# A change to a kernel

A Trainium2 kernel in raw Bass. Each change is traced through the code before it is run; then its result is given, and at the end why.

## The inputs

From the reference program:

~~~python
kernel_name = 'mk_gnn_resnorm_d4_gnn_r16_b4ee9a'
~~~

The reference program's inputs, by name, type and shape:

~~~text
x: float32 [6250, 128]
src: int32 [200000]
dst: int32 [200000]
edge_attr_3: float32 [200000, 3]
edge_weight1: float32 [200000, 1]
L0_gnn_t_emb: float32 [128]
L0_gnn_g1: float32 [128]
L0_gnn_bn1: float32 [128]
L0_gnn_W1: float32 [128, 128]
L0_gnn_b1: float32 [128]
L0_gnn_Wt1: float32 [128, 128]
L0_gnn_bt1: float32 [128]
L0_gnn_g2: float32 [128]
L0_gnn_bn2: float32 [128]
L0_gnn_W2: float32 [128, 128]
L0_gnn_b2: float32 [128]
L0_gnn_Wt2: float32 [128, 128]
L0_gnn_bt2: float32 [128]
L1_gnn_W: float32 [128, 128]
L1_gnn_att_src: float32 [4, 32]
L1_gnn_att_dst: float32 [4, 32]
L1_gnn_bias: float32 [128]
L2_gnn_Wq: float32 [128, 128]
L2_gnn_bq: float32 [128]
L2_gnn_Wk: float32 [128, 128]
L2_gnn_bk: float32 [128]
L2_gnn_Wv: float32 [128, 128]
L2_gnn_bv: float32 [128]
L2_gnn_We1: float32 [128, 1]
L2_gnn_be1: float32 [128]
L2_gnn_We2: float32 [8, 128]
L2_gnn_be2: float32 [8]
L2_gnn_Wo: float32 [128, 128]
L2_gnn_bo: float32 [128]
L2_gnn_ln_g: float32 [128]
L2_gnn_ln_b: float32 [128]
L3_gnn_W_msg: float32 [256, 128]
L3_gnn_b_msg: float32 [128]
L3_gnn_W_upd: float32 [256, 128]
L3_gnn_b_upd: float32 [128]
~~~

## The kernel

This version passes the check below. Parts that the changes do not touch are left out, as marked.

~~~python
import itertools
import math
from contextlib import ExitStack
import concourse.bass as bass
from concourse import mybir
F32 = mybir.dt.float32
BF16 = mybir.dt.bfloat16
F16 = mybir.dt.float16
I32 = mybir.dt.int32
ALU = mybir.AluOpType
ACT = mybir.ActivationFunctionType
AX = mybir.AxisListType
P = 128
# ... lines 14 to 22 left out
EP = P
EC = 1568
LAST = E - (EP - 1) * EC
# ... lines 26 to 34 left out
QUARTER = BODY // 4
QUARTERS = BODY // QUARTER
GB = BODY // G
MAX_RING = 4
SUM_RING = 4
NG = -(-((E + NB * (GE - 1)) // GE) // GB) * GB
T = NG * G
# ... lines 42 to 47 stand in the diff
TAIL = 112
TURNS = EC // ROUND_COLUMNS
QJ = 31
Q = QJ * P
SIDE = 8
SUB = 2 * SIDE
CELL_TURNS = Q // (2 * SUB)
# ... lines 55 to 59 left out
PAD = 200.0
AHEAD = 256
LATE = T // 4 - AHEAD
BATCH = 4
BATCHES = NG // BATCH
WIDTH = BATCH * G
STRIPS = 8
# ... lines 67 to 72 left out
assert NB % BC == 0 and 0 < LAST <= EC and EC % (2 * BODY) == 0 and T % P == 0
assert E + NB * (GE - 1) + EP * EC - E <= P * TD
# ... lines 75 to 83 left out
def copy(dve, out, rows):
    return dve.tensor_scalar(out, rows, 1.0, None, ALU.mult)
class Link:
    def __init__(self, sem):
        self.sem, self.base, self.n, self.turn, self.per = sem, 0, 0, 0, 0
    def loop(self, turn, per):
        self.base += self.n
        self.turn, self.per, self.n = turn, per, 0
    def end(self, turns):
        assert self.n == self.per, (self.n, self.per)
        self.base += turns * self.per
        self.turn, self.per, self.n = 0, 0, 0
    def __call__(self, eng, ins):
        ins.then_inc(self.sem, 1)
        self.n += 1
        eng.wait_ge(self.sem, self.turn * self.per + self.base + self.n)
class Bufs:
    pass
def allocate(nc, ctx, a, out):
    k = Bufs()
    k.a, k.out = a, out
    def sb(name, shape, dt=F32):
        return ctx.enter_context(nc.sbuf_tensor(name, shape, dt))
    def dram(name, shape):
        return nc.dram_tensor(name, shape, F32, kind="Internal").ap()
    numbers = itertools.count()
    k.phase_sems = []
    def phase_sem(name):
# ... lines 112 to 118 stand in the diff
    k.addr_dram = nc.dram_tensor("cell_addr", (QJ + 1, P), I32, kind="Internal").ap()
    k.cells_dram = dram("cells", ((NP + P) * NB, P))
    k.loc_rows_dram = nc.dram_tensor("loc_rows", (T, P), BF16, kind="Internal").ap()
    k.bias_dram = dram("bias", (P, T * H2))
    k.tab_h_dram = dram("tab_h", (NP, A1))
    k.tab_kv_dram = dram("tab_kv", (NP, 2 * C))
    k.value_rows_dram = dram("value_rows", (P, T * C))
    k.head_rows_dram = dram("head_rows", (P, T * A1))
# ... lines 127 to 129 left out
    k.row = sb("row", [P, 1])
# ... lines 131 to 147 left out
    k.acc = sb("acc", [P, NB * A2])
# ... lines 149 to 154 left out
    k.idx = sb("idx", [P, T], I32)
    k.loc = sb("loc", [P, T + G])
    k.cut = sb("cut", [P, T])
    k.block_of = {"dst": sb("block_dst", [1, NG + 1], I32), "src": sb("block_src", [1, NG + 1], I32)}
    k.big = sb("big", [P, T * H2])
    sizes = (BODY * A2, BODY * P, 2 * G * P, 4 * G * C)
    room = sb("room", [P, sum(sizes)])
    ends = [sum(sizes[:m + 1]) for m in range(4)]
    k.gat = room[:, 0:ends[0]].rearrange("p (m c) -> p m c", c=A2)
    k.oneh = room[:, ends[0]:ends[1]].rearrange("p (m c) -> p m c", c=P)
    k.hot_t = room[:, ends[1]:ends[2]].rearrange("p (m c) -> p m c", c=G * P)
    k.wk = room[:, ends[2]:ends[3]]
    k.chunk_room = room
# ... lines 168 to 170 left out
    half = WIDTH * P // 2
    at = BATCH * WIDTH * (A1 + P)
    spots = [at + r * half for r in range(3)] + [STRIPS * MAX_STRIP + BODY * A1]
    k.places = [k.big[:, spot:spot + half].bitcast(BF16) for spot in spots]
    at = 2 * WIDTH * P + NB * 12 + 5 * WIDTH * H1
    k.loc_pair = room[:, at:at + T // 2].bitcast(BF16)
    k.loc_tile = room[:, 0:T // 2].bitcast(BF16)
    at = 2 * WIDTH * P
    k.near = room[:, at:at + NB * 12].bitcast(BF16).rearrange("p (b f q) -> p b f q", f=2 * H1, q=3)
    k.rows = k.big[:, 0:BATCH * WIDTH * A1].rearrange("p (m c) -> p m c", c=A1)
    k.hots = k.big[:, BATCH * WIDTH * A1:BATCH * WIDTH * (A1 + P)].rearrange("p (m c) -> p m c", c=P)
    k.stage = k.big[:, STRIPS * MAX_STRIP:STRIPS * MAX_STRIP + BODY * A1].rearrange("p (m c) -> p m c", c=A1)
# ... lines 183 to 192 left out
    k.temb = sb("temb", [P, 1])
    k.be1 = sb("be1", [P, 1])
    k.we1 = sb("we1", [P, 1])
    k.we2 = sb("we2", [H2, P])
    k.we2t = sb("we2t", [P, H2])
    k.src_rec = k.big[0:EP, 0:4 * EC].rearrange("p (t f) -> p t f", f=4)
    k.dhi, k.mask, k.cell_key = (k.big[0:EP, i * EC:(i + 1) * EC] for i in range(4, 7))
# ... lines 200 to 206 stand in the diff
    hh = k.h[:, :, :].rearrange("p b c -> p (b c)")
# ... lines 208 to 213 stand in the diff
    k.cell_flag = hh[:, EC:EC + Q + P]
    k.cell_dst = xx[:, 2 * EC:2 * EC + Q // 2].bitcast(BF16)
    k.cell_src = room[:, 0:Q // 2].bitcast(BF16)
    spots = [room[:, Q // 2 + m * HOT:Q // 2 + (m + 1) * HOT] for m in range(3)]
    spots.append(xx[:, 2 * EC + Q // 2:2 * EC + Q // 2 + HOT])
    spots = [spot.bitcast(BF16).rearrange("p (o c i) -> p o c i", o=8, i=2) for spot in spots]
    k.cell_hot = ((spots[0], spots[1]), (spots[2], spots[3]))
    k.cell_rows = k.big[:, 2 * T:2 * T + QJ * 2 * P].rearrange("p (j c) -> p j c", c=2 * P)
# ... lines 222 to 225 left out
    k.strips = [k.big[:, m * HALF_NP:(m + 1) * HALF_NP] for m in range(4)]
    k.total = k.big[:, 0:NB * C]
    k.message_strips = k.strips[2:4] + [room[:, 0:HALF_NP]]
    k.message_total = k.big[:, NB * C:2 * NB * C]
    k.raw_s, k.raw_d = k.acc[0:EP, 0:EC].bitcast(I32), k.acc[0:EP, EC:2 * EC].bitcast(I32)
    k.shifted = k.acc[0:EP, 2 * EC:3 * EC].bitcast(I32)
    k.scan, k.posf = k.acc[0:EP, 3 * EC:4 * EC], k.acc[0:EP, 0:EC]
# ... lines 233 to 238 left out
def load_phase(nc, k):
    a = k.a
    loaded, iotas, filled, zero_done, padded = (k.sem(n) for n in (
        "loaded", "iotas", "filled", "zero_done", "padded"))
    link = Link(k.sem("const_step"))
    pattern = k.h[:, :, :].rearrange("p b c -> p (b c)")
    with nc.Block() as block:
        @block.sync
        def _(sp):
            count = [0]
            def load(dst, src):
                sp.dma_start(dst, src).then_inc(loaded, 16)
                count[0] += 16
            w = a["edge_weight1"].rearrange("e o -> (e o)")
            full = (EP - 1) * EC
            def load_rows(dst, src, lo, up):
                load(dst[lo:up, :], src[lo * EC:up * EC].rearrange("(p c) -> p c", c=EC))
            for dst, src in ((k.raw_s, a["src"]), (k.raw_d, a["dst"]), (k.w_f, w)):
                load_rows(dst, src, 0, 96)
            sp.wait_ge(padded, 3)
            for dst, src in ((k.raw_s, a["src"]), (k.raw_d, a["dst"]), (k.w_f, w)):
                load_rows(dst, src, 96, EP - 1)
                load(dst[EP - 1:EP, 0:LAST], src[full:E].rearrange("(o c) -> o c", o=1))
# ... lines 262 to 267 left out
                load(k.v[n][:, :], a[n].partition_broadcast(P))
            for n in ATTS:
                load(k.v[n][:, :], a[n].rearrange("h c -> (h c)").partition_broadcast(P))
            load(k.be2[:, :], a["L2_gnn_be2"].partition_broadcast(P))
            load(k.temb[:, :], a["L0_gnn_t_emb"].rearrange("(c o) -> c o", o=1))
            load(k.be1[:, :], a["L2_gnn_be1"].rearrange("(c o) -> c o", o=1))
            load(k.we1[:, :], a["L2_gnn_We1"])
            load(k.we2[:, :], a["L2_gnn_We2"])
# ... lines 276 to 290 stand in the diff
            pool.iota(k.idx[:, 0:NG], pattern=[[1, NG]], base=0, channel_multiplier=0).then_inc(iotas, 1)
            pool.iota(k.row_i[:, :], pattern=[[1, 1]], base=0, channel_multiplier=1).then_inc(iotas, 1)
        @block.vector
        def _(dve):
            half = TD // 2
# ... lines 296 to 306 stand in the diff
            link(dve, dve.tensor_copy(k.ramp[:, :], k.ramp_i[:, :]))
            link(dve, dve.tensor_copy(k.row[:, :], k.row_i[:, :]))
            dve.tensor_scalar(k.ident[:, :], k.ramp[:, :], k.row[:, 0:1], None, ALU.is_equal)
            dve.tensor_scalar(k.ident_bf[:, :], k.ramp[:, :], k.row[:, 0:1], None, ALU.is_equal)
            dve.tensor_scalar(k.ident_half[:, :], k.ramp[:, :], k.row[:, 0:1], None, ALU.is_equal)
            dve.tensor_scalar(k.lower[:, :], k.ramp[:, :], k.row[:, 0:1], None, ALU.is_lt)
            dve.tensor_copy(k.ramp_pair[:, :, 0], k.ramp[:, :])
            dve.tensor_copy(k.ramp_pair[:, :, 1], k.ramp[:, :])
            dve.tensor_scalar(k.below[:, :], k.ramp[:, :], k.row[:, 0:1], None, ALU.is_gt)
            dve.tensor_scalar(k.upto[:, :], k.ramp[:, :], k.row[:, 0:1], None, ALU.is_ge).then_inc(k.const, 1)
def fields_phase(nc, k):
    link = Link(k.sem("field_step"))
    with nc.Block() as block:
        @block.vector
        def _(dve):
            dve.tensor_copy(k.src_rec[:, :, 2], k.w_f)
            dve.memset(k.src_rec[:, :, 3], 0.0)
# ... lines 324 to 328 left out
            link(dve, dve.tensor_scalar(k.mask, k.dhi, float(NB), PAD, ALU.is_ge, ALU.mult))
            link(dve, dve.tensor_tensor(k.dst_rec[:, :, 1], k.shifted, k.mask, ALU.add))
            dve.tensor_scalar(k.src_rec[:, :, 0], k.raw_d, float(NP - 1), None, ALU.min)
            dve.tensor_scalar(k.dst_rec[:, :, 0], k.raw_s, float(NP - 1), None, ALU.min)
# ... lines 333 to 335 left out
            link(dve, dve.tensor_scalar(k.mask, k.shi_bf, float(NB), PAD, ALU.is_ge, ALU.mult))
            dve.tensor_tensor(k.src_rec[:, :, 1], k.shifted, k.mask, ALU.add)
# ... lines 338 to 340 left out
def pairs(row):
    return row.rearrange("p (o i) -> p o i", i=2)
def one_hots(dve, k, out, row, width, first=0):
    ramp = k.ramp_pair[:, 0:width, :].unsqueeze(1).to_broadcast([P, 8, width, 2])
    return dve.tensor_tensor(out[:, :, first:first + width, :], ramp, pairs(row).unsqueeze(2).to_broadcast([P, 8, width, 2]),
# ... lines 346 to 349 left out
def count_phase(nc, k):
# ... lines 351 to 354 left out
    link = Link(k.sem("count_step"))
# ... lines 356 to 373 left out
    before, shift = k.tmp[0:NB1, 192:192 + NB1], k.cell_shift[0:NB1, :]
    count, base = k.cell_count[0:NB1, :], k.cell_base[0:NB1, :]
    with nc.Block() as block:
        @block.vector
        def _(dve):
# ... lines 379 to 418 left out
            dve.tensor_scalar(past, k.loc[0:NB, 0:NG], end, None, ALU.is_ge).then_inc(compared, 1)
            link(dve, dve.tensor_copy(dst_end, prefix[0:NB, 2:3]))
            dve.tensor_scalar(dst_past, k.loc[0:NB, 0:NG], dst_end, None, ALU.is_ge).then_inc(dst_compared, 1)
            for which, done, bank in (("src", tabled, 4), ("dst", dst_tabled, 6)):
                dve.wait_ge(done, 1)
                table = k.block_of[which]
# ... lines 425 to 462 left out
class Stream:
    def __init__(self, k):
# ... lines 465 to 469 left out
        self.link = Link(k.sem("stream_step"))
        self.shifted, self.framed = k.sem("stream_shifted"), k.sem("stream_framed")
        size = NB1 * 8
        room = k.chunk_room
        hots = [room[:, m * size:(m + 1) * size].bitcast(BF16).rearrange("p (o c i) -> p o c i", o=8, i=2)
                for m in range(4)]
        self.hot_s, self.hot_d = hots[0:2], hots[2:4]
        room = room[:, 4 * size:]
        self.turn_sb = [room[0:NB1, m * 512:(m + 1) * 512] for m in range(2)]
        room = room[:, 1024:]
        self.tables = [room[0:NB1, m * P:m * P + 2 * NB1] for m in range(2)]
        room = room[:, 2 * P:]
        self.earlier = room[:, 0:4 * P]
        room = room[:, 4 * P:]
        self.matches = []
        for u in range(4):
            self.matches.append(room[:, 0:(u + 1) * P // 2].bitcast(BF16))
            room = room[:, (u + 1) * P // 2:]
        self.chosen = room[:, 0:8 * NB1].rearrange("p (f u c) -> p f u c", f=2, u=4)
        room = room[:, 8 * NB1:]
        take = lambda m: room[:, m * 32:(m + 1) * 32].rearrange("p (s t) -> p s t", s=2)
# ... lines 491 to 493 left out
        self.slots = k.h[:, :, :].rearrange("p b c -> p (b c)")[0:EP, 0:2 * EC].bitcast(I32)\
# ... lines 495 to 498 left out
    def vector(self, dve):
        k, link = self.k, self.link
# ... lines 501 to 504 left out
        def body(i, r, first, last):
            for g in range(QUADS):
                quad = i * QUADS + g
                dve.wait_ge(self.spread, quad + 1)
                for u in range(4):
                    m = g * 4 + u
                    ins = dve.scalar_tensor_tensor(
# ... lines 512 to 514 left out
                ins.then_inc(self.ranked, 1)
# ... lines 516 to 521 left out
                for f in range(2):
                    look = self.look_bank[g % 2][:, :].rearrange("p (o i c) -> p o i c", o=2, i=2)
                    hot = self.hot_d[r][:, 2 * g:2 * g + 2, :, :].rearrange("p o c i -> p o i c")
                    ins = dve.tensor_tensor(self.chosen[:, f, :, :].rearrange("p (o i) c -> p o i c", o=2),
                                            look[:, :, :, f * NB1:(f + 1) * NB1], hot, ALU.mult)
                ins.then_inc(self.chosen_of, 1)
# ... lines 528 to 539 left out
            dve.scalar_tensor_tensor(self.slots[:, :, bass.ds(i * ROUND_COLUMNS, ROUND_COLUMNS)], self.low_f, float(TD),
# ... lines 541 to 556 left out
    def tensor(self, pe):
# ... lines 558 to 575 left out
        def body(i, r, first, last):
            for g in range(QUADS):
                quad = i * QUADS + g
                pe.wait_ge(self.table_copied, quad + 1)
                for m in range(g * 4, g * 4 + 4):
                    ins = pe.matmul(self.table, column(self.hot_s[r], m, NB1), column(self.hot_d[r], m, NB1),
                                    start=False, stop=False, skip_group_check=True)
                ins.then_inc(self.added, 1)
# ... lines 584 to 593 left out
                for u in range(4):
                    ins = pe.matmul(self.look_bank[g % 2][:, u * P:u * P + 2 * NB1],
                                    self.turn_sb[g % 2][:, u * P:(u + 1) * P], self.tables[g % 2],
                                    start=True, stop=True)
                ins.then_inc(self.looked, 1)
# ... lines 599 to 632 left out
class Incidence:
    def __init__(self, nc, k):
# ... lines 635 to 637 left out
        self.link = Link(k.sem("incidence_step"))
        self.loads = [(b * 2, min(2, QJ - b * 2)) for b in range(-(-QJ // 2))]
        self.of_row = k.acc[0:NB, 0:Q]
        acc = k.acc[:, Q:]
        self.table = acc[0:NB, 0:5 * NB]
        acc = acc[:, 256:]
        self.past = acc[0:NB, 0:QC]
        acc = acc[:, 512:]
        self.work = [acc[0:NB, m * 64:m * 64 + NB] for m in range(6)]
        acc = acc[:, 384:]
        self.products = acc[:, 0:2 * 5 * NB]
        acc = acc[:, 512:]
        self.below, self.hot = (acc[:, m * 2 * NB:(m + 1) * 2 * NB].rearrange("p (j d) -> p j d", d=NB)
                                for m in range(2))
        acc = acc[:, 4 * NB:]
        self.which = acc[:, 0:2]
        self.found = acc[:, 2:2 + 5 * (QJ + 1)].rearrange("p (j f) -> p j f", f=5)
        acc = acc[:, 256:]
        self.number, self.valid, self.last, self.value, self.first, self.apart = (
            acc[:, m * 32:m * 32 + QJ] for m in range(6))
        acc = acc[:, 192:]
        self.low, self.up, self.scale, self.spare_i, self.spare, self.spare_1, self.back, self.sign, self.stride, \
# ... lines 660 to 663 left out
    def vector(self, dve):
        k, link = self.k, self.link
# ... lines 666 to 685 left out
        link(dve, dve.tensor_scalar(self.scale, k.row[0:NB, 0:1], float(NP), 1.0, ALU.mult, ALU.add))
# ... lines 687 to 707 left out
        for b, (j, n) in enumerate(self.loads):
            dve.wait_ge(self.chosen, b + 1)
            rows = k.psum[b % 8][:, 0:n * 5 * NB].rearrange("p (j f d) -> p j f d", f=5, d=NB)
            below, hot, which = self.below[:, 0:n, :], self.hot[:, 0:n, :], self.which[:, 0:n]
            products = self.products[:, 0:n * 5 * NB].rearrange("p (j f d) -> p j f d", f=5, d=NB)
            link(dve, dve.tensor_tensor(below, rows[:, :, 0, :], self.number[:, j:j + n].unsqueeze(2)
                                        .to_broadcast([P, n, NB]), ALU.is_le))
            link(dve, dve.tensor_reduce(which, below, AX.X, ALU.add))
            link(dve, dve.tensor_tensor(hot, k.ramp[:, 0:NB].unsqueeze(1).to_broadcast([P, n, NB]),
                                        which.unsqueeze(2).to_broadcast([P, n, NB]), ALU.is_equal))
            link(dve, dve.tensor_tensor(products, rows, hot.unsqueeze(2).to_broadcast([P, n, 5, NB]), ALU.mult))
# ... lines 719 to 738 left out
        link(dve, dve.tensor_copy(self.spare, self.spare_i))
        link(dve, dve.tensor_scalar(self.spare, self.spare, float(NB * NP), None, ALU.add))
        link(dve, dve.tensor_scalar(self.spare_1, self.spare, 1.0, None, ALU.add))
        link(dve, dve.tensor_scalar(self.value, found[4], self.spare_1, None, ALU.subtract))
        link(dve, dve.tensor_tensor(self.value, self.value, self.last, ALU.mult))
        dve.tensor_scalar(k.inc_addr[:, 0:QJ], self.value, self.spare, None, ALU.add).then_inc(self.addressed, 1)
# ... lines 745 to 757 left out
    def gpsimd(self, pool):
        order = self.of_row.bitcast(I32).rearrange("p (i m) -> p i m", m=SUB)
        pool.iota(order[:, :, 0:SIDE], pattern=[[SIDE, Q // SUB], [1, SIDE]], base=0, channel_multiplier=0)\
            .then_inc(self.numbered, 1)
        pool.iota(order[:, :, SIDE:SUB], pattern=[[-SIDE, Q // SUB], [-1, SIDE]], base=Q - 1, channel_multiplier=0)\
            .then_inc(self.numbered, 1)
    def sync(self, sp):
        k = self.k
        stored = k.sem("incidence_stored")
        sp.wait_ge(self.addressed, 1)
        with self.nc.allow_non_contiguous_dma(reason="one integer per incidence"):
            sp.dma_start(k.addr_dram.rearrange("j p -> p j"), k.inc_addr[:, :]).then_inc(stored, 16)
        sp.wait_ge(stored, 16)
class Scatter:
    SETS = 3
    def __init__(self, k, key):
# ... lines 774 to 780 stand in the diff
            if slotted and t % ROUND_COLUMNS == 0:
                pool.wait_ge(slotted, t // ROUND_COLUMNS + 1)
            if extra and t == lo + 4 * ROUND_COLUMNS:
                extra(pool)
            turn, r = divmod((t - lo) // HALF, self.SETS)
            if (t - lo) % HALF == 0 and turn:
# ... lines 787 to 793 stand in the diff
    turned = k.sem("we2_turned")
    scatter, head, stream, incidence = Scatter(k, "src"), Scatter(k, "dst"), Stream(k), Incidence(nc, k)
    with nc.Block() as block:
        @block.gpsimd
        def _(pool):
            incidence.gpsimd(pool)
            scatter.gpsimd(pool, 0, EC, slotted=stream.slotted)
            head.gpsimd(pool, 0, HEAD)
# ... lines 802 to 819 left out
def second_scatter_phase(nc, k):
    scatter = Scatter(k, "dst")
    loaded, turned, copied, rowed, halved, sined, taken = (k.sem("cut_" + s) for s in (
        "loaded", "turned", "copied", "rowed", "halved", "sined", "taken"))
# ... lines 824 to 830 left out
    link = Link(k.sem("cut_step"))
    rec = k.acc[:, 0:T * 4].rearrange("p (t f) -> p t f", f=4)
    w, hh = k.big[:, 0:T], k.big[:, T:2 * T]
# ... lines 834 to 836 left out
    hid = k.idx[:, 0:2 * W * P].bitcast(F32).rearrange("p (r c) -> p r c", r=2)
    mix = (k.psum[4], k.psum[5])
    cell_bank = ((k.psum[0], k.psum[1]), (k.psum[6], k.psum[7]))
    rows = [k.chunk_room[:, m * 3 * P:(m + 1) * 3 * P] for m in range(4)]
# ... lines 841 to 851 left out
    with nc.Block() as block:
        @block.gpsimd
        def _(pool):
# ... lines 855 to 860 left out
            scatter.gpsimd(pool, HEAD, EC - TAIL, extra=cell_rows)
        @block.sync
        def _(sp):
            sp.dma_start(rec, k.by_src_dram.rearrange("(p t) f -> p t f", p=P)[:, 0:T, :]).then_inc(loaded, 16)
            for m in range(T // P):
                sp.wait_ge(copied, m + 1)
                sp.dma_start(k.inc_rows_dram[m * P:(m + 1) * P, :], rows[m % 4][:, 0:2 * P]).then_inc(rowed, 16)
                sp.dma_start(k.w_rows_dram[m * P:(m + 1) * P, :], rows[m % 4][:, 2 * P:3 * P]).then_inc(rowed, 16)
# ... lines 869 to 902 left out
        def _(pe):
            pe.wait_ge(loaded, 16)
            for m in range(T // P):
                if m >= 2:
                    pe.wait_ge(copied, m - 1)
                for u, f in enumerate((0, 1, 2)):
                    last = pe.transpose(k.psum[m % 2][:, u * P:(u + 1) * P], rec[:, m * P:(m + 1) * P, f], k.ident[:, :])
                last.then_inc(turned, 1)
            pe.wait_ge(copied, T // P)
# ... lines 912 to 967 left out
        def _(act):
# ... lines 969 to 984 left out
            def keep_bias(j, n):
                act.wait_ge(mixed, j * (2 * U) + n + 1)
                act.activation(k.big[:, bass.ds((j * (2 * U) + n) * (W * H2), W * H2)], mix[n % 2][:, 0:W * H2],
# ... lines 988 to 1009 left out
        def _(dve):
            dve.tensor_copy(k.tail_rec, k.dst_rec[:, EC - TAIL:EC, :])
            dve.tensor_copy(k.tail_pos, k.pos["dst"][:, EC - TAIL:EC])
            dve.wait_ge(loaded, 16)
            for m in range(T // P):
# ... lines 1015 to 1017 left out
                dve.tensor_copy(rows[m % 4], k.psum[m % 2][:, 0:3 * P]).then_inc(copied, 1)
            link(dve, dve.tensor_scalar(w, rec[:, :, 2], 0.5 / CUTOFF, None, ALU.mult))
# ... lines 1020 to 1025 left out
            neg = k.loc[:, 0:T]
            link(dve, dve.tensor_scalar(neg, rec[:, :, 1], float(P), NEG, ALU.is_ge, ALU.mult))
            dve.wait_ge(sined, 1)
            link(dve, dve.tensor_scalar(w, w, 0.5, 0.5, ALU.mult, ALU.add))
            link(dve, dve.scalar_tensor_tensor(k.cut[:, :], rec[:, :, 2], CUTOFF, w, ALU.is_lt, ALU.mult))
            dve.wait_ge(copied, T // P)
# ... lines 1032 to 1068 left out
            lg = k.big[:, :].rearrange("p (t h) -> p t h", h=H2)
            link(dve, dve.tensor_tensor(lg, lg, neg.unsqueeze(2).to_broadcast([P, T, H2]), ALU.add))
            dve.tensor_tensor(lg, lg, k.be2[:, :].unsqueeze(1).to_broadcast([P, T, H2]), ALU.add)
def prepare_phase(nc, k):
    turned, copied, summed, spread, plus_one, rooted = (k.sem("prep_" + n) for n in (
        "turned", "copied", "summed", "spread", "plus_one", "rooted"))
    link = Link(k.sem("prep_step"))
# ... lines 1076 to 1081 left out
    with nc.Block() as block:
        @block.sync
        def _(sp):
            sp.dma_start(k.x[:, 0:NB - 1, :], k.a["x"][0:(NB - 1) * P, :].rearrange("(b p) c -> p b c", p=P))\
                .then_inc(x_loaded, 16)
            sp.dma_start(k.bias_dram, k.big[:, :]).then_inc(spilled, 16)
# ... lines 1088 to 1113 left out
        def _(dve):
# ... lines 1115 to 1123 left out
            link(dve, dve.reciprocal(k.dinv[:, :], k.dinv[:, :]))
            dve.wait_ge(summed, 1)
            for m, (b, bt) in enumerate((("L0_gnn_b1", "L0_gnn_bt1"), ("L0_gnn_b2", "L0_gnn_bt2"))):
                link(dve, dve.tensor_tensor(k.v[b][:, :], k.v[b][:, :], k.v[bt][:, :], ALU.add))
                link(dve, dve.tensor_tensor(k.v[b][:, :], k.v[b][:, :], k.psum[2][:, m * C:(m + 1) * C],
                                            ALU.add))
            dve.wait_ge(msg_joined, 1)
# ... lines 1131 to 1152 stand in the diff
    for m in range(z * QUARTER, (z + 1) * QUARTER):
        gather_column(k, pool, m)
def gather_column(k, pool, m):
    pool.indirect_dma_start(
        k.stage[:, m % BODY, :], None, k.tab_h_dram,
        bass.IndirectOffsetOnAxis(k.idx[:, m:m + 1], axis=0)).then_inc(k.gathered[m % BODY], 16)
def store_quad(k, sp, kept, z):
# ... lines 1160 to 1164 left out
def maximum_phase(nc, k):
    n = "gat_max_"
    loaded = [k.sem(f"{n}loaded{r}") for r in range(STRIPS)]
# ... lines 1168 to 1170 left out
    link = Link(k.sem(n + "step"))
    cells = k.cells_dram.rearrange("(s p d) c -> s p (d c)", p=P, d=NB)
    strips = [k.big[:, r * MAX_STRIP:(r + 1) * MAX_STRIP] for r in range(STRIPS)]
# ... lines 1174 to 1179 left out
    with nc.Block() as block:
# ... lines 1181 to 1192 left out
        def _(act):
            def load(m):
                c, src = steps[m]
                lo, blocks = spans[c]
                act.dma_start(strips[m % STRIPS][:, 0:blocks * P], cells[src, :, lo * P:(lo + blocks) * P])\
                    .then_inc(loaded[m % STRIPS], 16)
            load(0)
            rows = k.tab_h_dram.rearrange("(b p) c -> p b c", p=P)
            with nc.allow_non_contiguous_dma(reason="four floats beside each row"):
                act.dma_start(rows[:, :, 0:C], k.h[:, :, :]).then_inc(tabled, 16)
                act.dma_start(rows[:, :, C:A1], k.asrc[:, :, :]).then_inc(tabled, 16)
# ... lines 1204 to 1217 left out
        def _(pe):
            for u, (lo, count) in enumerate(turns):
                for m in range(lo, lo + count):
                    ins = pe.transpose(k.psum[u][:, (m - lo) * P:(m - lo + 1) * P], k.loc[:, m * P:(m + 1) * P],
                                       k.ident[:, :])
                ins.then_inc(flipped, 1)
            pe.wait_ge(rowed, len(turns))
            for q, (c, h, b, width) in enumerate(folds):
# ... lines 1226 to 1229 left out
                for u in range(width):
                    ins = pe.transpose(k.psum[q % 8][:, u * P:(u + 1) * P], tops[h][:, (b + u) * P:(b + u + 1) * P],
                                       k.ident[:, :])
                ins.then_inc(turned, 1)
        @block.vector
        def _(dve):
            for m, (c, src) in enumerate(steps):
                lo, blocks = spans[c]
                dve.wait_ge(loaded[m % STRIPS], 16 * (m // STRIPS + 1))
                strip = strips[m % STRIPS][:, 0:blocks * P]
                for h in range(H1):
                    mine = tops[h][:, 0:blocks * P]
                    if src == 0:
                        ins = dve.tensor_scalar(mine, strip, k.small_asrc[:, src, h:h + 1], None, ALU.min)
                    else:
                        dve.wait_ge(taken, (m - 1) * H1 + h + 1)
                        ins = dve.scalar_tensor_tensor(mine, strip, k.small_asrc[:, src, h:h + 1], mine,
                                                       ALU.min, ALU.max)
                    ins.then_inc(taken, 1)
# ... lines 1249 to 1259 left out
def weighted_phase(nc, k):
# ... lines 1261 to 1264 left out
    loaded = [k.sem(f"gat_loaded{r}") for r in range(BATCH)]
    kept = [k.sem(f"gat_kept{q}") for q in range(QUARTERS)]
    blocks = k.block_of["dst"]
    near = k.near[:, :, :, :].rearrange("p b f q -> p (b f q)")
    half = WIDTH * P // 2
    hot_t = [k.chunk_room[:, r * half:(r + 1) * half].bitcast(BF16) for r in range(2)]
    mark = [k.chunk_room[:, (2 + r) * half:(3 + r) * half].bitcast(BF16) for r in range(2)]
# ... lines 1272 to 1294 left out
    def slots(r):
# ... lines 1296 to 1299 left out
    with nc.Block() as block:
# ... lines 1301 to 1305 left out
        def _(sp):
# ... lines 1307 to 1314 left out
            for b in range(BATCHES):
# ... lines 1316 to 1320 left out
                sp.dma_start(k.rows[:, slots(b), :], k.head_rows_dram[:, b * WIDTH * A1:(b + 1) * WIDTH * A1]
                             .rearrange("p (m c) -> p m c", c=A1)).then_inc(loaded[b % BATCH], 16)
# ... lines 1323 to 1328 left out
        def _(act):
            def step(i, r, has):
                if has(2):
                    b = i * BATCH + (r - 2)
                    act.wait_ge(scored, b + 1)
                    act.activation(k.rows[:, slots(r - 2), C:A1], z[r % 2], ACT.Exp).then_inc(weighed, 1)
                if has(0):
# ... lines 1336 to 1338 left out
                    act.activation(k.hots[:, slots(r), :].rearrange("p (o i) c -> p o i c", i=2),
# ... lines 1340 to 1343 left out
        def _(pe):
            def step(i, r, has):
                if has(4):
# ... lines 1347 to 1349 left out
                    for u in range(BATCH):
                        pe.wait_ge(added, b * BATCH + u + 1)
                        for t in range(G):
                            m = slots(r).start + u * G + t
                            ins = pe.matmul(agg[u][:, 0:A1], k.hots[:, m, :], k.rows[:, m, :],
                                            start=(t == 0), stop=(t == G - 1))
                        ins.then_inc(matched, 1)
                if has(1):
# ... lines 1358 to 1361 left out
                    for t in range(WIDTH):
                        ins = pe.matmul(vb[(r - 1) % 2][:, t * look:(t + 1) * look], hot_t[(r - 1) % 2][:, t * P:(t + 1) * P],
                                        near[:, bass.ds(numbers[t // G] * look, look)], start=True, stop=True)
                    ins.then_inc(looked, 1)
            steps(pe, step)
        @block.vector
        def _(dve):
            def step(i, r, has):
# ... lines 1370 to 1377 left out
                if has(0):
# ... lines 1379 to 1381 left out
                    dve.tensor_scalar(hot_t[r % 2], places[r], k.row[:, 0:1], None, ALU.is_equal).then_inc(crossed, 1)
                    wait(dve, hot, b - 1)
                    hots = mark[r % 2].rearrange("p (o c i) -> p o c i", c=P, i=2)
                    pair = k.loc_pair[:, bass.ds(b * WIDTH, WIDTH)].rearrange("p (o i) -> p o i", i=2)
# ... lines 1386 to 1388 left out
                if has(3):
                    b = i * BATCH + (r - 3)
                    dve.wait_ge(weighed, b + 1)
                    rows = k.rows[:, slots(r - 3), 0:C].rearrange("p t (h c) -> p t h c", h=H1)
                    wts = k.rows[:, slots(r - 3), C:A1].unsqueeze(3).to_broadcast([P, WIDTH, H1, D1])
                    dve.tensor_tensor(rows, rows, wts, ALU.mult).then_inc(ready, 1)
                add(0)
                if has(2):
# ... lines 1397 to 1402 left out
                    dve.wait_ge(loaded[(r - 2) % BATCH], (i + (r - 2) // BATCH) * 16 + 16)
                    wait(dve, scored, b)
                    dve.tensor_tensor(sums, k.rows[:, slots(r - 2), C:A1], values[:, :, 0:H1], ALU.add)\
# ... lines 1406 to 1422 left out
def gather_phase(nc, k, name, rows, strips, total, scatter_tail=False):
    n = name + "_"
    ring = len(strips)
    loaded = [k.sem(f"{n}loaded{r}") for r in range(ring)]
# ... lines 1427 to 1429 left out
    steps = [(half, src) for half in range(2) for src in range(NB)]
    mine_a, mine_v = range(0, 4), range(4, BANKS)
    quads = [(b, min(4, NB - b)) for b in range(0, NB, 4)]
    def drain(half, b):
        return k.acc[:, half * HALF_NP + b * WID:half * HALF_NP + (b + 1) * WID], k.psum[b][:, 0:WID]
    with nc.Block() as block:
        if scatter_tail:
# ... lines 1437 to 1443 stand in the diff
            for m, (half, src) in enumerate(steps):
                if m >= ring:
                    sp.wait_ge(summed, (m - ring + 1) * BANKS)
                sp.dma_start(strips[m % ring], cells[src, :, half * HALF_NP:(half + 1) * HALF_NP])\
                    .then_inc(loaded[m % ring], 16)
        @block.tensor
        def _(pe):
            for m, (half, src) in enumerate(steps):
                pe.wait_ge(loaded[m % ring], 16 * (m // ring + 1))
                for b in range(BANKS):
                    if half and src == 0:
# ... lines 1455 to 1458 left out
                    pe.matmul(k.psum[b][:, 0:WID], rows[:, src, :], strips[m % ring][:, b * WID:(b + 1) * WID],
# ... lines 1460 to 1470 left out
        def _(act):
            for half in range(2):
                for b in mine_a:
                    act.wait_ge(summed, (half * NB + NB - 1) * BANKS + b + 1)
                    to, frm = drain(half, b)
# ... lines 1476 to 1482 left out
        def _(dve):
            for half in range(2):
                for b in mine_v:
                    dve.wait_ge(summed, (half * NB + NB - 1) * BANKS + b + 1)
                    to, frm = drain(half, b)
# ... lines 1488 to 1492 left out
class Chunk:
    def __init__(self, nc, k, name):
        self.nc, self.k, self.name = nc, k, name
        self.link = Link(k.sem(name + "_step"))
        self.rows_ready, self.turned, self.copied, self.product, self.asked, self.given, self.to_store, \
            self.stored = (k.sem(f"{name}_{s}") for s in (
                "rows_ready", "turned", "copied", "product", "asked", "given", "to_store", "stored"))
        self.room = k.sem(name + "_room")
        f = k.chunk_room
        w = BC * C
        parts = [f[:, m * w:(m + 1) * w].rearrange("p (b c) -> p b c", c=C) for m in range(6)]
        self.ys, self.ss, self.yt, self.o = parts[0:2], parts[2:4], parts[4], parts[5]
# ... lines 1505 to 1507 left out
    def ask(self, dve, i, n, per):
        dve.wait_ge(self.given, i * per + n)
    def norm(self, dve, i, n, per, src, dst):
        k, link, st = self.k, self.link, self.k.st
# ... lines 1512 to 1519 left out
        self.ask(dve, i, n, per)
        link(dve, dve.reciprocal(st[:, :, 10], st[:, :, 9]))
        for b in range(BC):
            last = dve.tensor_scalar(dst[:, b, :], src[:, b, :], st[:, b, 6:7], st[:, b, 10:11],
# ... lines 1524 to 1529 left out
def by_heads(rows, heads):
    return rows.rearrange("p b (h d) -> p b h d", h=heads)
def halves():
    return ((0, 0, 4), (1, 4, BC))
def dense_phase(nc, k, name, before, after, mats, jobs, stores=()):
    c = Chunk(nc, k, name)
    link = c.link
    with nc.Block() as block:
        @block.vector
        def _(dve):
            def first_half(i):
                c.select(i)
                if stores and i >= 2:
                    dve.wait_ge(c.room, i)
# ... lines 1544 to 1555 left out
        def _(act):
            for i in range(NCH):
                c.select(i)
                for n, job in enumerate(jobs):
                    if job == "turn":
# ... lines 1561 to 1566 left out
                        last.then_inc(c.copied, 1)
# ... lines 1568 to 1572 left out
        def _(pe):
            for i in range(NCH):
# ... lines 1575 to 1581 left out
                pe.wait_ge(c.copied, i + 1)
# ... lines 1583 to 1590 left out
        if stores:
            @block.sync
            def _(sp):
                sp.sem_inc(c.room, 1)
                for i in range(NCH):
                    c.select(i)
                    sp.wait_ge(c.to_store, i + 1)
                    for table, rows in stores:
                        sp.dma_start(table.rearrange("(b p) c -> p b c", p=P)[:, bass.ds(i * BC, BC), :], rows(c))\
                            .then_inc(c.stored, 16)
                    sp.wait_ge(c.stored, i * (16 * len(stores)) + 16 * len(stores))
                    sp.sem_inc(c.room, 1)
# ... lines 1603 to 1610 left out
        link = c.link
# ... lines 1612 to 1614 left out
    before.links = 5
# ... lines 1616 to 1618 left out
        link = c.link
        inv = k.dinv[:, bass.ds(i * BC, BC)].unsqueeze(2).to_broadcast([P, BC, C])
        link(dve, dve.tensor_tensor(by_blocks(k.h, i), product(k, 0), inv, ALU.mult))
    after.links = 1
    return after
def gcn_sum(k, c, dve, i, bias):
    link = c.link
    inv = k.dinv[:, bass.ds(i * BC, BC)].unsqueeze(2).to_broadcast([P, BC, C])
    acc = k.total[:, bass.ds(i * (BC * C), BC * C)].rearrange("p (b c) -> p b c", c=C)
# ... lines 1628 to 1633 left out
        link = c.link
# ... lines 1635 to 1638 left out
    before.links = 7
# ... lines 1640 to 1642 left out
        link = c.link
# ... lines 1644 to 1649 left out
    before.links = 8
    def after(c, dve, i):
        link = c.link
# ... lines 1653 to 1658 left out
    after.links = 5
# ... lines 1660 to 1662 left out
    link = Link(k.sem(name + "_step"))
# ... lines 1664 to 1705 left out
def leaky(dve, link, out, rows, tmp):
    link(dve, dve.tensor_scalar(tmp, rows, 0.2, None, ALU.mult))
    link(dve, dve.tensor_tensor(out, rows, tmp, ALU.max))
def gat_maximum_phase(nc, k):
    asked, given = k.sem("self_asked"), k.sem("self_given")
    link = Link(k.sem("self_step"))
# ... lines 1712 to 1735 left out
def stage_gat_out(k):
# ... lines 1737 to 1739 left out
        link = c.link
        acc = k.acc[:, bass.ds(i * (BC * A1), BC * A1)].rearrange("p (b c) -> p b c", c=A1)
# ... lines 1742 to 1757 left out
    before.links = 11
    def after(c, dve, i):
        link = c.link
        link(dve, dve.tensor_tensor(by_blocks(k.h, i), product(k, 0), c.bc(k.v["L2_gnn_bq"][:, :]), ALU.add))
        dve.wait_ge(c.room, i + 1)
        link(dve, dve.tensor_tensor(c.o, product(k, 1), c.bc(k.v["L2_gnn_bk"][:, :]), ALU.add))
        dve.tensor_tensor(c.s, product(k, 2), c.bc(k.v["L2_gnn_bv"][:, :]), ALU.add).then_inc(c.to_store, 1)
    after.links = 2
    return before, after, tanh_job
def attend_phase(nc, k):
    sem = lambda name: k.sem("att_" + name)
    hot, turned, copied, looked, multiplied, scored, ready, matched, added, tabbed = (sem(n) for n in (
        "hot", "turned", "copied", "looked", "multiplied", "scored", "ready", "matched", "added", "tabbed"))
# ... lines 1771 to 1774 left out
    RING, WIDE, BATCH = 16, 2 * C + H2, 4
# ... lines 1776 to 1778 left out
    link = Link(sem("step"))
# ... lines 1780 to 1782 left out
    far = k.big[:, 0:size].rearrange("p (m c) -> p m c", c=WIDE)
    bias = k.big[:, size:size + 2 * BATCH * G * H2].rearrange("p (r c) -> p r c", r=2)
    at = size + 2 * BATCH * G * H2
    lg = k.big[:, at:at + 2 * BATCH * G * H2].rearrange("p (r c) -> p r c", r=2)
    at += 2 * BATCH * G * H2
    prod = k.big[:, at:at + 2 * G * C].rearrange("p (s c) -> p s c", s=2)
    at += 2 * G * C
    part, top, run = k.big[:, at:at + H2], k.big[0:H2, at + 8:at + 9], k.big[0:H2, at + 9:at + 10]
    spot, base = k.big[0:H2, at + 16:at + 24], k.big[:, at + 24:at + 40].rearrange("p (r h) -> p r h", r=2)
    gap, fade = k.big[:, at + 40:at + 48], k.big[:, at + 48:at + 56]
    last = k.big[:, at + 64:at + 64 + NB * H2]
# ... lines 1794 to 1797 left out
    rows = k.h[:, :, :].rearrange("p b c -> p (b c)")
# ... lines 1799 to 1832 left out
    with nc.Block() as block:
# ... lines 1834 to 1847 left out
        def _(pool):
            for first in range(0, T, QUARTER):
# ... lines 1850 to 1852 left out
                for m in range(first, first + QUARTER):
                    pool.indirect_dma_start(
                        far[:, m % (G * RING), 0:2 * C], None, k.tab_kv_dram,
                        bass.IndirectOffsetOnAxis(k.idx[:, m:m + 1], axis=0)).then_inc(came[m % (G * RING)], 16)
        @block.scalar
        def _(act):
            def turn_hot(g, i, j):
                act.wait_ge(turned, g + 1)
                act.activation(hot_t[:, j % 2, :], tb[j % 2][:, 0:G * P], ACT.Copy).then_inc(copied, 1)
            def make_hot(g, i, j):
                wait(act, matched, g + 1 - RING)
                for t in range(G):
                    ins = act.activation(apart_hot[:, j % 2, t * P:(t + 1) * P], k.ramp[:, :], ACT.Abs,
                                         bias=k.loc[:, bass.ds(columns(i, j) + t, 1)], scale=-1.0)
                ins.then_inc(far_off, 1)
# ... lines 1868 to 1884 left out
        def _(pe):
            def turn(g, i, j):
                pe.wait_ge(hot, g + 1)
                wait(pe, copied, g - 1)
                for t in range(G):
                    ins = pe.transpose(tb[j % 2][:, t * P:(t + 1) * P], oneh[:, slot(j) + t, :], k.ident[:, :])
                ins.then_inc(turned, 1)
            def look(g, i, j):
                b = block_number(pe, g)
                pe.wait_ge(copied, g + 1)
                wait(pe, multiplied, g - 1)
                for t in range(G):
                    ins = pe.matmul(vb[j % 2][:, t * C:(t + 1) * C], hot_t[:, j % 2, t * P:(t + 1) * P],
                                    rows[:, bass.ds(b * C, C)], start=True, stop=True)
                ins.then_inc(looked, 1)
# ... lines 1900 to 1906 left out
            def multiply(g, i, j):
                pe.wait_ge(ready, g + 1)
                wait(pe, added, g)
                for t in range(G):
                    ins = pe.matmul(agg[j % 2][:, 0:A2], oneh[:, slot(j) + t, :], far[:, slot(j) + t, C:WIDE],
                                    start=(t == 0), stop=(t == G - 1))
                ins.then_inc(matched, 1)
# ... lines 1914 to 2010 left out
        link = c.link
        acc = k.acc[:, bass.ds(i * (BC * A2), BC * A2)].rearrange("p (b c) -> p b c", c=A2)
# ... lines 2013 to 2017 left out
    before.links = 2
    def after(c, dve, i):
        link = c.link
# ... lines 2021 to 2028 left out
    after.links = 13
# ... lines 2030 to 2034 left out
        link = c.link
# ... lines 2036 to 2045 left out
    link = c.link
# ... lines 2047 to 2107 left out
        before, after, tanh_job = stage_gat_out(k)
# ... lines 2109 to 2132 left out
~~~

## The check

Each version is built for the chip and then run in the instruction-level simulator with its race detector on. The run must end, and the outputs must be finite and agree with the reference within bounds. A version can fail by a data race, a semaphore race, a deadlock, NaN or inf, wrong values, a read of memory that it has not written, or a refusal by the build. The simulator fills memory that was never written with NaN and refuses most reads of bytes that still belong to an earlier tile.

## Change 1, to the kernel above

~~~diff
--- before.py
+++ after.py
@@ -42,6 +42,7 @@
 IT = T // BODY
 TD = T + 8
 ROUND_COLUMNS = 16
+ROW = 16
 QUADS = ROUND_COLUMNS // 4
 MIDDLE = 1592.0
 HEAD = 48
@@ -112,7 +113,7 @@
         k.phase_sems.append(nc.alloc_semaphore(name=f"{name}_{next(numbers)}"))
         return k.phase_sems[-1]
     k.sem = phase_sem
-    k.by_dst_dram = dram("by_dst", (P * TD, 2))
+    k.by_dst_dram = dram("by_dst", (P * TD, ROW))
     k.by_src_dram = dram("by_src", (P * TD, 4))
     k.w_rows_dram = dram("w_rows", (T, P))
     k.inc_rows_dram = dram("inc_rows", (T, 2 * P))
@@ -200,7 +201,8 @@
     k.dhi_bf = k.big[0:EP, 7 * EC:7 * EC + EC // 2].bitcast(BF16)
     k.dlo_bf = k.big[0:EP, 7 * EC + EC // 2:8 * EC].bitcast(BF16)
     xx = k.x[:, :, :].rearrange("p b c -> p (b c)")
-    k.dst_rec = xx[0:EP, 0:2 * EC].rearrange("p (t f) -> p t f", f=2)
+    k.dst_flat = xx[0:EP, 0:2 * EC]
+    k.dst_rec = k.dst_flat.rearrange("p (t f) -> p t f", f=2)
     k.w_f = xx[0:EP, 2 * EC:3 * EC]
     k.shi_bf = xx[0:EP, 3 * EC:3 * EC + EC // 2].bitcast(BF16)
     k.key_half = xx[0:EP, 3 * EC + EC // 2:4 * EC].bitcast(F16)
@@ -208,6 +210,7 @@
     k.zeros = hh[0:EP, 0:EC]
     k.pos = {"src": hh[0:EP, EC:2 * EC].bitcast(I32), "dst": hh[0:EP, 0:EC].bitcast(I32)}
     spare = room[:, 6 * BC * C:6 * BC * C + 3 * TAIL]
+    k.tail_flat = spare
     k.tail_rec = spare[:, 0:2 * TAIL].rearrange("p (t f) -> p t f", f=2)
     k.tail_pos = spare[:, 2 * TAIL:3 * TAIL].bitcast(I32)
     HOT = P * 2 * 8 // 2
@@ -276,15 +279,16 @@
             sp.wait_ge(loaded, count[0])
         @block.scalar
         def _(act):
-            act.wait_ge(filled, 2)
+            act.wait_ge(filled, 1)
             half = TD // 2
             rows = k.by_src_dram.rearrange("(p s r) f -> p s (r f)", p=P, s=2)
             for s in range(2):
                 act.dma_start(rows[:, s, :], pattern[:, 0:half * 4]).then_inc(zero_done, 16)
-            rows = k.by_dst_dram.rearrange("(p s r) f -> p s (r f)", p=P, s=2)
-            for s in range(2):
-                act.dma_start(rows[:, s, :], pattern[:, half * 4:half * 6]).then_inc(zero_done, 16)
-            act.wait_ge(zero_done, 64)
+            parts = ROW // 2
+            rows = k.by_dst_dram.rearrange("(p s r) f -> p s (r f)", p=P, s=parts)
+            for s in range(parts):
+                act.dma_start(rows[:, s, :], pattern[:, 0:half * 4]).then_inc(zero_done, 16)
+            act.wait_ge(zero_done, 16 * (2 + parts))
         @block.gpsimd
         def _(pool):
             pool.iota(k.ramp_i[:, :], pattern=[[1, P]], base=0, channel_multiplier=0).then_inc(iotas, 1)
@@ -296,11 +300,9 @@
             dve.memset(k.raw_s[96:EP, :], NP).then_inc(padded, 1)
             dve.memset(k.raw_d[96:EP, :], NP).then_inc(padded, 1)
             dve.memset(k.w_f[96:EP, :], 0.0).then_inc(padded, 1)
-            link(dve, dve.memset(pattern[:, 0:half * 6], 0.0))
+            link(dve, dve.memset(pattern[:, 0:half * 4], 0.0))
             p4 = pattern[:, 0:half * 4].rearrange("p (r f) -> p r f", f=4)
-            p2 = pattern[:, half * 4:half * 6].rearrange("p (r f) -> p r f", f=2)
             dve.memset(p4[:, :, 1:2], PAD).then_inc(filled, 1)
-            dve.memset(p2[:, :, 1:2], PAD).then_inc(filled, 1)
             dve.memset(k.ones[:, :], 1.0)
             dve.wait_ge(iotas, 3)
             dve.tensor_copy(k.loc[:, 0:NG], k.idx[:, 0:NG])
@@ -774,7 +776,8 @@
         self.k = k
         self.scattered = [k.sem(f"scattered_{key}{r}") for r in range(self.SETS)]
         self.target = {"src": k.by_src_dram, "dst": k.by_dst_dram}[key]
-        self.rec = {"src": k.src_rec, "dst": k.dst_rec}[key]
+        self.flat, self.fields, self.row = {
+            "src": (k.src_rec.rearrange("p t f -> p (t f)"), 4, 4), "dst": (k.dst_flat, 2, ROW)}[key]
         self.slots = k.pos[key]
     def gpsimd(self, pool, lo, up, slotted=None, extra=None):
         for t in range(lo, up):
@@ -787,7 +790,7 @@
                 pool.wait_ge(self.scattered[r], turn * HALF * 16)
             pool.indirect_dma_start(
                 self.target, bass.IndirectOffsetOnAxis(self.slots[:, t:t + 1], axis=0),
-                self.rec[:, t, :], None).then_inc(self.scattered[r], 16)
+                self.flat[:, t * self.fields:t * self.fields + self.row], None).then_inc(self.scattered[r], 16)
         for r in range(self.SETS):
             pool.wait_ge(self.scattered[r], ((up - lo) // HALF - r + self.SETS - 1) // self.SETS * HALF * 16)
 def rank_phase(nc, k):
@@ -1131,22 +1134,30 @@
             for m, w in enumerate(msg):
                 dve.tensor_copy(w[:, :], k.psum[3][:, m * C:(m + 1) * C])
 def lists_phase(nc, k, which):
-    loaded = k.sem("lists_loaded")
-    full = {"dst": 2, "src": 4}[which]
-    source = {"dst": k.by_dst_dram, "src": k.by_src_dram}[which]
-    rec = k.acc[:, 0:T * full].rearrange("p (t f) -> p t f", f=full)
+    loaded, copied = [k.sem(f"lists_loaded{r}") for r in range(2)], k.sem("lists_copied")
+    full, parts = {"dst": (ROW, 4), "src": (4, 1)}[which]
+    source = {"dst": k.by_dst_dram, "src": k.by_src_dram}[which].rearrange("(p t) f -> p t f", p=P)
+    room = {"dst": k.big, "src": k.acc}[which]
+    per = T // parts
+    rec = [room[:, m * per * full:(m + 1) * per * full].rearrange("p (t f) -> p t f", f=full)
+           for m in range(min(parts, 2))]
     with nc.Block() as block:
         @block.sync
         def _(sp):
-            sp.dma_start(rec, source.rearrange("(p t) f -> p t f", p=P)[:, 0:T, :]).then_inc(loaded, 16)
+            for m in range(parts):
+                if m >= 2:
+                    sp.wait_ge(copied, m - 1)
+                sp.dma_start(rec[m % 2], source[:, m * per:(m + 1) * per, :]).then_inc(loaded[m % 2], 16)
         @block.vector
         def _(dve):
-            dve.wait_ge(loaded, 16)
-            dve.tensor_copy(k.idx[:, 0:T], rec[:, :, 0])
-            dve.tensor_copy(k.loc[:, 0:T], rec[:, :, 1])
+            for m in range(parts):
+                dve.wait_ge(loaded[m % 2], 16 * (m // 2) + 16)
+                dve.tensor_copy(k.idx[:, m * per:(m + 1) * per], rec[m % 2][:, :, 0])
+                ins = dve.tensor_copy(k.loc[:, m * per:(m + 1) * per], rec[m % 2][:, :, 1])
+                if which == "dst":
+                    ins = dve.tensor_copy(k.loc_pair[:, m * per:(m + 1) * per], rec[m % 2][:, :, 1])
+                ins.then_inc(copied, 1)
             dve.memset(k.loc[:, T:T + G], PAD)
-            if which == "dst":
-                dve.tensor_copy(k.loc_pair, rec[:, :, 1])
 def gather_quad(k, pool, kept, z, first):
     if z >= first + QUARTERS:
         pool.wait_ge(kept[z % QUARTERS], ((z - first) // QUARTERS) * 16)
@@ -1437,7 +1448,7 @@
             @block.gpsimd
             def _(pool):
                 scatter = Scatter(k, "dst")
-                scatter.rec, scatter.slots = k.tail_rec, k.tail_pos
+                scatter.flat, scatter.slots = k.tail_flat, k.tail_pos
                 scatter.gpsimd(pool, 0, TAIL)
         @block.sync
         def _(sp):
~~~

### Trace

1. Hunks in order.
 - Constant `ROW = 16`.
 - `by_dst_dram` grows from 2 to 16 floats a row.
 - `k.dst_flat` is a flat view of `xx[0:EP, 0:2*EC]`; `k.dst_rec` is built on it.
 - `k.tail_flat = spare`, 3*TAIL = 336 columns of `room`.
 - `load_phase`, scalar engine: waits `filled` 1, zeroes `by_dst_dram` in 8 parts, final wait `16 * (2 + parts)`.
 - `load_phase`, vector engine: memset shrinks to `half*4`, `p2` is gone.
 - `Scatter`: `flat`, `fields`, `row` replace `rec`; the source is `flat[:, t*fields : t*fields+row]`.
 - `lists_phase`: "dst" loads in 4 parts through two buffers in `k.big`, with semaphores `loaded[0..1]` and `copied`; "src" keeps `k.acc`, one part.
 - `gather_phase`: the tail scatter sets `scatter.flat`.

2. The fill. Does the 4-wide pattern put PAD in the right field of a 16-wide row? `assert ... T % P == 0` gives TD = T+8 divisible by 8. With `s=parts`=8, r = TD/8 and r*f = 2*TD. The source `pattern[:, 0:half * 4]` is TD/2*4 = 2*TD columns, so the shapes match. The pattern is 0, PAD, 0, 0 repeating; 2*TD is a multiple of 16, so each row starts at phase 0: field 0 is 0, field 1 is PAD. Fields 5, 9 and 13 are PAD too, which matters only if they are read. All P*TD rows are covered.

3. Fill semaphores. `filled` now gets one increment, from the `p4` memset, and the wait is 1. The full memset is linked before it, so both writes precede the DMAs. `zero_done`: 2 + 8 DMAs give 160, and the wait is 160. These counts agree.

4. Does anything rely on the lost memset of `pattern[:, half*4:half*6]`? It covered columns 2*TD to 3*TD of `k.h`, half of it PAD at every second column. Printed later views are `zeros`, `pos`, `cell_flag` and the stream's slots. A reader that wanted zeros there could not have used those alternating PADs; the writers of `cell_flag` are in left-out lines. A dependence on values is therefore implausible.

5. Width of the scatter source. For "dst", t=0 reads columns 0..16, t=47 reads 94..110, and t=48 reads 96..112. The last in the second phase is t = EC-TAIL-1 = 1455, columns 2910..2926, inside 3136. No slice is clipped. For "src", `t*4:t*4+4` is the former record exactly.

6. Tail. t=111 reads 222..238 of 336. Columns 224..238 are `tail_pos`, integers seen as float32. `dve.tensor_copy(k.tail_rec...)` and `dve.tensor_copy(k.tail_pos...)` wrote all 336 columns in the second scatter phase. Small integers are denormals, not NaN, and they land in fields 2..15. The only printed reader takes fields 0 and 1. The bytes are initialised.

7. Do the wider reads meet a write? Reads past record t are of later records in the same view. In `rank_phase` the reads end at column 110; `cell_dst` and one `cell_hot` start at `2*EC` in `xx`, above 110 columns. In the second phase the reads end at 2926; the vector engine also only reads `dst_rec[:, EC-TAIL:EC]`, starting at 2912. The 14 new columns 2912..2926 would race only with an unseen writer; x itself is loaded in the prepare phase. In `gather_phase` the tail positions are read only, as indices already were.

8. Scatter destination. Each index selects one row of 16 floats in `[P*TD, 16]`, and the source is `[P, 16]`. Rows do not overlap, so a wide write cannot spill into a neighbour's record. The Trainium skill's DMA page says duplicate destination indices in one DMA keep only one writer; the indices are unchanged. Do the two dict entries exist at construction? `k.src_rec` is `big[0:EP, 0:4*EC]`, whose `t f` merge contiguously, and `k.dst_flat` is set in `allocate`. `scatter.fields` and `row` stay 2 and 16 for the tail object. The operand is in order.

9. `lists_phase("dst")` space. per = T/4, full = 16, so each buffer is 4*T columns and two take 8*T. `k.big` has `T * H2` columns. H2: `gap` takes at+40:48 and `fade` 48:56, and `base` is 16 columns as `(r h)` with r=2, so H2 = 8. The two buffers fill `k.big` exactly. T is divisible by 4.

10. Semaphore trips. m=0: DMA to buffer 0, `loaded[0]` reaches 16. m=1: buffer 1, `loaded[1]` 16. m=2: `wait_ge(copied, 1)`, then buffer 0 again, 32. m=3: `wait_ge(copied, 2)`, buffer 1, 32. The vector engine waits 16, 16, 32, 32. Could two DMAs in flight share one semaphore? The second on `loaded[0]` is issued only after `copied` 1, which follows the wait on the full 16, so no. `copied` rises on the third copy of the part; VectorE's queue is strict FIFO, so the two earlier readers have finished. No cycle: part 0 and part 1 need no copy.

11. For "src": parts 1, `min(parts, 2)` makes one buffer, `acc[:, 0:4*T]` as before. `loaded[1]` is never used, which harms nothing.

12. Outputs. `idx`, `loc` and `loc_pair` slices m*per..(m+1)*per cover 0..T. `loc_pair` is T bf16 columns in `room`, not in `k.big`, so the staging does not overlap it. `loc[:, T:T+G]` keeps its memset.

13. Is `k.big` free when "dst" runs? The call site is in left-out lines. Earlier content: the bias, spilled by `sp.dma_start(k.bias_dram, k.big[:, :])`, and `k.total` and strips of the GCN gathers. `loc_pair` sits in `room` past `2 * WIDTH * P`, where chunk buffers of dense phases plausibly lie, so the passing order probably has the list after the dense phases. `maximum_phase` next writes strips and `stage` in `k.big`, while it transposes `k.loc`, so the list comes before it. The totals should be consumed by then. The tail scatter finishes in its own block by its final waits.

14. Weighing. Fill, widths, semaphores and space all close on printed lines. The riskiest access is the staging over all of `k.big`; `maximum_phase` claiming the same buffer for strips suggests it is dead. What remains is an unseen live range there, or an unseen writer of columns 2912..2926. The forecast is a pass.

Verdict before the run: it passes the check (chance of passing: 86 in 100).

### Result

The version passed the check. It also gave the right result on a Trainium2 chip.

## Why change 1 passed

A near version failed with a semaphore race:

~~~text
SemaphoreRace: DVE (I-18425) waits for semaphore $118 lists_loaded_153 >= 16, which can be met by SP (I-18416) (incremented it to 16) and also by SP (I-18417) (incremented it to 32): on hardware the wait may pass after either.
~~~

From that version to this one:

~~~diff
--- before.py
+++ after.py
@@ -1135,5 +1135,5 @@
                 dve.tensor_copy(w[:, :], k.psum[3][:, m * C:(m + 1) * C])
 def lists_phase(nc, k, which):
-    loaded, copied = k.sem("lists_loaded"), k.sem("lists_copied")
+    loaded, copied = [k.sem(f"lists_loaded{r}") for r in range(2)], k.sem("lists_copied")
     full, parts = {"dst": (ROW, 4), "src": (4, 1)}[which]
     source = {"dst": k.by_dst_dram, "src": k.by_src_dram}[which].rearrange("(p t) f -> p t f", p=P)
@@ -1148,9 +1148,9 @@
                 if m >= 2:
                     sp.wait_ge(copied, m - 1)
-                sp.dma_start(rec[m % 2], source[:, m * per:(m + 1) * per, :]).then_inc(loaded, 16)
+                sp.dma_start(rec[m % 2], source[:, m * per:(m + 1) * per, :]).then_inc(loaded[m % 2], 16)
         @block.vector
         def _(dve):
             for m in range(parts):
-                dve.wait_ge(loaded, 16 * m + 16)
+                dve.wait_ge(loaded[m % 2], 16 * (m // 2) + 16)
                 dve.tensor_copy(k.idx[:, m * per:(m + 1) * per], rec[m % 2][:, :, 0])
                 ins = dve.tensor_copy(k.loc[:, m * per:(m + 1) * per], rec[m % 2][:, :, 1])
~~~

The riskiest spot is the four-part "dst" load in `lists_phase`. Parts 0 and 1 are issued with no wait between them, because `if m >= 2` guards only the later ones.

In the near version both incremented the single `lists_loaded`. The message shows it: the DVE wait for 16 (I-18425) could be met by SP I-18416, which took it to 16, or by I-18417, which took it to 32. They are parts 0 and 1: only the "dst" load issues more than one DMA on this semaphore, and its first two take the count to 16 and to 32.

The DMA page of the Trainium skill gives the rule. A DMA's increment of 16 is posted by engines that finish independently, so two DMAs in flight on one semaphore can fill the count before the first has landed. The first copies could then read a stale buffer.

Here `.then_inc(loaded[m % 2], 16)` and `dve.wait_ge(loaded[m % 2], 16 * (m // 2) + 16)` give each buffer its own semaphore. Part 2 reuses `loaded[0]` only after `sp.wait_ge(copied, 1)`, and `copied` rises after the vector engine has waited for the full 16. Part 3 follows `copied` at 2 in the same way. So only one DMA is in flight per semaphore, and that same wait also keeps a buffer from being overwritten before its copies are done.

The wider scatter rows stay inside initialised columns, ending at 2926 of 3136 and 238 of 336.

The trace in hindsight. The forecast was right. Step 10 decided it: waits of 16, 16, 32, 32 on two semaphores, with part 2 held by `copied` 1; the recount agrees. It asked exactly the question that the near version's message answers.

Step 4 is incomplete where it says "Printed later views are `zeros`, `pos`, `cell_flag` and the stream's slots": `attend_phase` also views `k.h` as `rows`, and `maximum_phase` stores `k.h`. Step 7 misplaces one view: `cell_dst` starts at `2 * EC` in `xx`, but the `cell_hot` spot starts at `2 * EC + Q // 2`; both are still above the 110 columns read.

Steps 4, 7 and 13 rested on left-out lines: the users of the dropped fill, a writer of columns 2912 to 2926, and the call order that leaves `k.big` free. Step 13's "plausibly" and "should be consumed" were guesses. The pass settles these doubts for the simulator's check, and the chip run gave the right result.

To carry over. When one load is split into parts that alternate between two buffers, two parts can be in flight together and a wait asks for one part before the other, check that each buffer has its own DMA semaphore, and that a buffer's next load waits for an increment made after the previous load's full count was awaited.
